# A change to a kernel

A Trainium2 kernel in Tile for eight cores. Each change is traced through the code before it is run; then its result is given, and at the end why.

## The inputs

From the reference program:

~~~python
kernel_name = 'mk_decoder_postln_d1_seqx_r8_ddc8bf'
~~~

The reference program's inputs, by name, type and shape, before any split over the cores:

~~~text
x: bfloat16 [4, 512, 128]
ctx_1024: bfloat16 [4, 77, 128]
L0_attn_W_qkv: bfloat16 [384, 128]
L0_attn_W_o: bfloat16 [128, 128]
L0_xattn_Wq: bfloat16 [128, 128]
L0_xattn_bq: bfloat16 [128]
L0_xattn_Wk: bfloat16 [128, 128]
L0_xattn_bk: bfloat16 [128]
L0_xattn_Wv: bfloat16 [128, 128]
L0_xattn_bv: bfloat16 [128]
L0_xattn_Wo: bfloat16 [128, 128]
L0_xattn_bo: bfloat16 [128]
L0_ffn_Wg: bfloat16 [128, 8]
L0_ffn_W1: bfloat16 [8, 128, 512]
L0_ffn_b1: bfloat16 [8, 512]
L0_ffn_W2: bfloat16 [8, 512, 128]
L0_ffn_b2: bfloat16 [8, 128]
~~~

## The kernel

This version passes the check below. Lines that stand in the diff are not repeated here, as marked.

~~~python
import contextlib
import numpy as np
import concourse.bass as bass
from concourse import mybir
BF = mybir.dt.bfloat16
F32 = mybir.dt.float32
I32 = mybir.dt.int32
ACTF = mybir.ActivationFunctionType
ALU = mybir.AluOpType
AX = mybir.AxisListType
PSUM = bass.MemoryType.PSUM
ET = mybir.EngineType
H, HD, D, E, HID = 16, 8, 128, 8, 512
SK = 77
# ... lines 15 to 20 stand in the diff
        "x": (("core_a", "core_b"), None, None),
        "ctx_1024": (("core_a", "core_b"), None, None),
    }
def _tables():
# ... lines 25 to 38 stand in the diff
        tabf[:, 128 + j] = ((pos % 32) // 8 == j) * HD ** -0.5
    for row in range(16):
        r, j = row // 2, row % 2
        tabf[row, 132] = 4 * (r // 2) + BLKS[r % 2][j]
    return np.ascontiguousarray(tab).astype(ml_dtypes.bfloat16), tabf.astype(np.float32)
def kernel(tc, ins, outs):
    nc = tc.nc
    out = outs[0]
    tab_np, tabf_np = _tables()
    tab_d = nc.inline_tensor(tab_np, name="tab")
    tabf_d = nc.inline_tensor(tabf_np, name="tabf")
# ... lines 50 to 56 stand in the diff
        def fbank(tag, shape, dt=F32, name="f"):
            return ps_f.tile(shape, dt, name=name, tag=tag)
# ... lines 59 to 158 stand in the diff
        nc.gpsimd.tensor_copy(out=pidf[:], in_=pid_i[0:16, :])
        pre = cst.tile([16, 2, 128], BF, name="pre")
        for i, (ct_, add) in enumerate(((-1.0, 0.0), (-3.0, 3.0))):
            a = cst.tile([16, 1], F32, name=f"ordA{i}")
            nc.gpsimd.tensor_scalar(out=a[:], in0=tc_[0:16, :], scalar1=ct_, scalar2=add, op0=ALU.mult, op1=ALU.add)
            b = cst.tile([16, 1], F32, name=f"ordB{i}")
            nc.gpsimd.tensor_scalar(out=b[:], in0=pidf[:], scalar1=2.0, scalar2=a[:], op0=ALU.mult, op1=ALU.add)
            m1 = cst.tile([16, 1], F32, name=f"ordM{i}")
            nc.gpsimd.tensor_scalar(out=m1[:], in0=tabf[0:16, 132:133], scalar1=b[:], scalar2=None, op0=ALU.is_lt)
            pmul(pre[:, i, :], ones[0:16, :], m1[:])
        wgf = cst.tile([128, E], F32, name="wgf")
        nc.gpsimd.tensor_copy(out=wgf[:], in_=wg[:])
        sel = cst.tile([128, 2, 2], BF, name="sel")
# ... lines 172 to 245 stand in the diff
        def heads_out(i):
            pvt, ca, cb, _ = banks[i]
            rl = wk.tile([128, H, 1], F32, name="rl")
            nc.vector.reciprocal(out=rl[:], in_=pvt[:, :, HD:HD + 1])
            at = wk.tile([128, H, HD], BF, name="at")
            nc.vector.tensor_tensor(
                out=at[:], in0=pvt[:, :, 0:HD], in1=rl[:].to_broadcast([128, H, HD]), op=ALU.mult
            )
            mm(cb, at[:].rearrange("p h d -> p (h d)"), ident)
        def guard(pvt, lo, hi, i, n):
            sl = pvt[:, :, lo:hi]
            junk = wk.tile([128, H, hi - lo], BF, name="junk")
            nc.vector.tensor_scalar(
                out=junk[:], in0=sl, scalar1=1e-13, scalar2=0.0, op0=ALU.is_ge, op1=ALU.add, accum_out=good[:, i, n:n + 1]
            )
            nc.vector.tensor_scalar(
                out=junk[:], in0=sl, scalar1=1e13, scalar2=0.0, op0=ALU.is_le, op1=ALU.add,
                accum_out=good[:, i, n + 1:n + 2],
            )
# ... lines 265 to 271 stand in the diff
            mm(ca, woT, aT[:], start=False)
            yield
            sq = wk.tile([128, 128], BF, name="sq")
            nc.scalar.activation(out=sq[:], in_=ca, func=ACTF.Square)
            mm(cb, onesd[:], sq[:])
            caf = wk.tile([128, 128], BF, name="caf")
            nc.vector.tensor_copy(out=caf[:], in_=ca)
            yield
            r = wk.tile([128, 128], F32, name="r")
            nc.scalar.activation(out=r[:], in_=cb, func=ACTF.Ln, bias=epsc[:])
            mm(cb, wqxT, caf[:])
            nc.scalar.activation(out=r[:], in_=r[:], func=ACTF.Exp, scale=-0.5)
            yield
            q = wk.tile([128, 128], F32, name="q")
            nc.vector.tensor_tensor(out=q[:], in0=cb, in1=r[:], op=ALU.mult)
            nc.vector.tensor_scalar(out=qx[i][:], in0=q[:], scalar1=bcf[:, 0:1], scalar2=None, op0=ALU.add)
            yield
            nc.vector.tensor_tensor(out=x1r[i][:], in0=ca, in1=r[:], op=ALU.mult)
            nc.gpsimd.tensor_scalar(
                out=x1r[i][:], in0=x1r[i][:], scalar1=1.0, scalar2=bcf[:, 2:3], op0=ALU.mult, op1=ALU.add
            )
            guard(pvt, HD, HD + 2, i, 0)
        def chain2(i):
            pvt, ca, cb, lgp = banks[i]
            heads_out(i)
            mm(ca, x1r[i][:], identf, stop=False)
            yield
            aT = wk.tile([128, 128], BF, name="aT")
            nc.vector.tensor_copy(out=aT[:], in_=cb)
            mm(ca, aT[:], woxT, start=False)
            yield
            st = wk.tile([128, 6], F32, name="st2")
            nc.vector.bn_stats(out=st[:], in_=ca)
            mv = wk.tile([128, 2], F32, name="mv2")
            nc.vector.bn_aggr(out=mv[:], in_=st[:])
# ... lines 307 to 329 stand in the diff
            s, gp = key
            sc = ps_sc.tile([128, 2, 512], F32, name="sc", tag="sc")
            sc_t[key] = sc
            for gi in range(2):
                g = gp * 2 + gi
                r = slice(32 * g, 32 * g + 32)
                if s in SLOT:
                    ks, qs, _, _ = SLOT[s]
                    mm(sc[:, gi, :], kT[r, ks, :], qbd[r, qs, :, :].rearrange("p j q -> p (j q)"))
                else:
                    for j in range(4):
                        mm(sc[0:SK, gi, j * 128:(j + 1) * 128], kbd[r, j, :], qx[s][r, :], start=(j == 0))
        def X(key):
            s, gp = key
            pr = pp.tile([128, 2, 4, 128], BF, name="pr", tag="pr")
            pr_t[key] = pr
            n = 128 if s in SLOT else SK
            nc.scalar.activation(
# ... lines 348 to 358 stand in the diff
            pr = pr_t.pop(key)
            for gi in range(2):
                for j in range(4):
                    h = (gp * 2 + gi) * 4 + j
                    if s in SLOT:
                        for vslot, blk in SLOT[s][3]:
# ... lines 365 to 379 stand in the diff
        kx0 = cst.tile([128, SK], BF, name="kx0")
        kbd = cst.tile([128, 4, SK], BF, name="kbd")
# ... lines 382 to 401 stand in the diff
                for j in range(4):
                    pmul(kbd[:, j, :], kx0[:], hmask[j])
                nc.vector.tensor_tensor(
# ... lines 405 to 519 stand in the diff
        for i in range(2):
            nc.vector.max(out=mx[:, i, :], in_=lg[:, i, :])
        oh = cst.tile([128, 2, 17], BF, name="oh")
        nc.vector.tensor_tensor(
            out=oh[:, :, 0:16].rearrange("p i (k e) -> p i k e", k=2),
            in0=lg[:].unsqueeze(2).to_broadcast([128, 2, 2, 8]),
            in1=mx[:, :, 0:2].unsqueeze(3).to_broadcast([128, 2, 2, 8]), op=ALU.is_equal,
        )
        gs = cst.tile([128, 2, 2], F32, name="gs")
        nc.vector.tensor_tensor(out=gs[:], in0=good[:, :, 0:2], in1=good[:, :, 2:4], op=ALU.add)
# ... lines 530 to 539 stand in the diff
        with tc.collective(replica_groups=GROUP, shared_outs=[call[:]], sems=1) as cc:
            (recv,) = cc.sems
            inc = cc.remote_dma_broadcast_einops(call[:], ct[:], remote_sem=recv, repeat="R p f -> S (R p) f")
            cc.wait_inc(recv, inc, acquire=[call[:]])
        dm = cst.tile([128, 2, 8], F32, name="dm")
        nc.vector.tensor_tensor(out=dm[:], in0=mx[:], in1=mx[:, :, 0:1].to_broadcast([128, 2, 8]), op=ALU.subtract)
# ... lines 546 to 553 stand in the diff
        nc.vector.reciprocal(out=thn[:], in_=thn[:])
        ez = cst.tile([128, 2, 8], F32, name="ez")
        nc.vector.scalar_tensor_tensor(out=ez[:], in0=th[:], scalar=1.0, in1=thn[:], op0=ALU.add, op1=ALU.mult)
        z = cst.tile([128, 2, 1], F32, name="z")
        nc.vector.reduce_sum(out=z[:], in_=ez[:], axis=AX.X)
        s2 = cst.tile([128, 2, 1], F32, name="s2")
        nc.vector.tensor_tensor(out=s2[:], in0=ez[:, :, 0:1], in1=ez[:, :, 1:2], op=ALU.add)
        den = cst.tile([128, 2, 1], F32, name="den")
        nc.vector.scalar_tensor_tensor(out=den[:], in0=z[:], scalar=1e-9, in1=s2[:], op0=ALU.mult, op1=ALU.add)
        nc.vector.reciprocal(out=den[:], in_=den[:])
        wts = cst.tile([128, 2, 2], F32, name="wts")
        nc.vector.tensor_tensor(out=wts[:], in0=ez[:, :, 0:2], in1=den[:].to_broadcast([128, 2, 2]), op=ALU.mult)
        wo = cst.tile([128, 2, 2, 8], F32, name="wo")
        nc.vector.tensor_tensor(
            out=wo[:], in0=oh[:, :, 0:16].rearrange("p i (k e) -> p i k e", k=2),
# ... lines 569 to 580 stand in the diff
        tot1 = cst.tile([128, 1, E], F32, name="tot1")
        nc.vector.tensor_scalar(out=tot1[:], in0=cp[:, 2:3, 0:8], scalar1=CAP, scalar2=None, op0=ALU.min)
        p2 = cst.tile([128, 2, 2, 8], F32, name="p2")
        nc.vector.tensor_copy(out=p2[:, :, 0, :], in_=cp[:, 0:2, 0:8])
        nc.vector.tensor_tensor(
            out=p2[:, :, 1, :], in0=cp[:, 0:2, 8:16], in1=tot1[:].to_broadcast([128, 2, 8]), op=ALU.add
        )
        kw = cst.tile([128, 2, 2, 8], F32, name="kw")
# ... lines 589 to 624 stand in the diff
            with tc.collective(replica_groups=GROUP, shared_outs=[dst], sems=1) as cc:
                inc = cc.remote_dma_broadcast_einops(
                    dst, mine[:, i, :], remote_sem=cc.sems[0], repeat="R (t w) d -> S t R (w d)", sizes={"w": 2}
                )
                cc.wait_inc(cc.sems[0], inc, acquire=[dst])
            ev = dst.rearrange("t (b u) f -> t b u f", u=2)
# ... lines 631 to 641 stand in the diff
~~~

## The check

Each version is built for the chip and then run in the instruction-level simulator with its race detector on. The run must end, and the outputs must be finite and agree with the reference within bounds. A version can fail by a data race, a semaphore race, a deadlock, NaN or inf, wrong values, a read of memory that it has not written, or a refusal by the build. The simulator fills memory that was never written with NaN and refuses most reads of bytes that still belong to an earlier tile. Tile gives a tile its slot at its first write; tiles of one tag take their slots in the order in which the code first writes them, while other ready work may be reordered; a deadlock over slots is found when the kernel is built.

## Change 1, to the kernel above

~~~diff
--- before.py
+++ after.py
@@ -15,6 +15,7 @@
 CAP = 256.0
 EPS = 1e-5
 BLKS = ((0, 3), (1, 2))
+XBLK = ((0, 2, 3, 1, 3), (1, 0, 1, 0, 2))
 GROUP = [list(range(8))]
 def input_shard_spec():
     return {
@@ -25,14 +26,14 @@
     import ml_dtypes
     slopes = np.array([(2.0 ** -0.5) ** (i + 1) for i in range(H)])
     pos = np.arange(128)
-    tab = np.zeros((128, 3 * 128 + 4 * 32))
-    tab[:, 0:128] = np.eye(128)
-    tab[:, 128:256] = np.eye(128) - 1.0 / 128
-    tab[:, 256:384] = pos[:, None] <= pos[None, :]
-    for kb in range(4):
+    def weights(kb):
         blk = np.ones((128, H, 2))
         blk[:, :, 0] = np.exp(-slopes[None, :] * (kb * 128 + pos)[:, None])
-        tab[:, 384 + kb * 32:416 + kb * 32] = blk.reshape(128, 32)
+        return blk.reshape(128, 32)
+    none = np.zeros((128, 32))
+    wa = [weights(0), none, weights(1), weights(3), weights(2)]
+    wb = [weights(1), weights(0), weights(0), weights(2), none]
+    tab = np.concatenate([np.eye(128) - 1.0 / 128, *wa, *wb], axis=1)
     tabf = np.zeros((128, 128 + 8))
     tabf[:, 0:128] = np.eye(128)
     for j in range(4):
@@ -50,7 +51,8 @@
     with contextlib.ExitStack() as es:
         cst = es.enter_context(tc.tile_pool(name="cst", bufs=1))
         wk = es.enter_context(tc.tile_pool(name="wk", bufs=2))
-        pp = es.enter_context(tc.tile_pool(name="pp", bufs=4))
+        pp = es.enter_context(tc.tile_pool(name="pp", bufs=6))
+        dram = es.enter_context(tc.tile_pool(name="dram", bufs=1, space=bass.MemoryType.DRAM))
         ps_sc = es.enter_context(tc.tile_pool(name="ps_sc", bufs=2, space=PSUM))
         ps_b = es.enter_context(tc.tile_pool(name="ps_b", bufs=1, space=PSUM))
         ps_f = es.enter_context(tc.tile_pool(name="ps_f", bufs=1, space=PSUM))
@@ -59,100 +61,130 @@
         def mm(o, lhsT, rhs, start=True, stop=True):
             nc.tensor.matmul(o, lhsT=lhsT, rhs=rhs, start=start, stop=stop, skip_group_check=True)
         es.enter_context(tc.manual_schedule(engines={ET.PE, ET.Activation, ET.DVE, ET.SP}))
-        nc.scalar.preload_act_table_set("natural_log_exp_and_others")
-        ident_t = cst.tile([128, 128], BF, name="ident")
-        ident = ident_t[:]
-        nc.gpsimd.memset(ident, 1.0)
-        nc.gpsimd.affine_select(
-            out=ident, in_=ident, pattern=[[1, 128]], compare_op=ALU.is_equal, fill=0.0, base=0, channel_multiplier=-1
-        )
+        xs = cst.tile([128, 4, D], BF, name="xs")
+        nc.sync.dma_start(out=xs[:], in_=ins["x"][:, :, :].rearrange("b (p s) d -> p (b s) d", s=4))
         pid_i = cst.tile([128, 1], I32, name="pid_i")
-        nc.sync.dma_start(out=pid_i[:], in_=nc.partition_id_tensor[:, :].bitcast(I32).to_broadcast([128, 1]))
-        xs = cst.tile([128, 4, D], BF, name="xs")
-        nc.sync.dma_start(out=xs[:], in_=ins["x"][:, :, :].rearrange("b (s p) d -> p (b s) d", p=128))
+        nc.scalar.dma_start(out=pid_i[:], in_=nc.partition_id_tensor[:, :].bitcast(I32).to_broadcast([128, 1]))
         wqkv = cst.tile([128, 3, D], BF, name="wqkv")
         nc.scalar.dma_start(out=wqkv[:], in_=ins["L0_attn_W_qkv"][:, :].rearrange("(p s) d -> p s d", s=3))
+        nc.scalar.preload_act_table_set("natural_log_exp_and_others")
         tabf = cst.tile([128, 136], F32, name="tabf")
-        nc.scalar.dma_start(out=tabf[:], in_=tabf_d[:, :])
-        tab = cst.tile([128, 512], BF, name="tab")
+        nc.sync.dma_start(out=tabf[:], in_=tabf_d[:, :])
+        tab = cst.tile([128, 448], BF, name="tab")
         nc.sync.dma_start(out=tab[:], in_=tab_d[:, :])
-        wx = cst.tile([128, 5, D], BF, name="wx")
-        for i, n in enumerate(("L0_attn_W_o", "L0_xattn_Wo", "L0_xattn_Wk", "L0_xattn_Wv", "L0_xattn_Wq")):
-            nc.gpsimd.dma_start(out=wx[:, i, :], in_=ins[n][:, :])
         cx = cst.tile([SK, D], BF, name="cx")
         nc.sync.dma_start(out=cx[:], in_=ins["ctx_1024"][:, :, :].rearrange("b s d -> (b s) d"))
+        wx = cst.tile([128, 5, D], BF, name="wx")
+        w1 = cst.tile([128, E, HID], BF, name="w1")
+        w2 = cst.tile([128, E, 4, D], BF, name="w2")
+        for q in range(2):
+            nc.sync.dma_start(
+                out=w1[:, 4 * q:4 * q + 4, :], in_=ins["L0_ffn_W1"][4 * q:4 * q + 4, :, :].rearrange("e d h -> d e h")
+            )
         bcol = cst.tile([128, 3], BF, name="bcol")
         for i, n in enumerate(("L0_xattn_bq", "L0_xattn_bk", "L0_xattn_bo")):
             nc.sync.dma_start(out=bcol[:, i:i + 1], in_=ins[n][:].unsqueeze(1))
         bvb = cst.tile([SK, D], BF, name="bvb")
         nc.sync.dma_start(out=bvb[:], in_=ins["L0_xattn_bv"][:].unsqueeze(0).to_broadcast([SK, D]))
-        b1t = cst.tile([128, HID], BF, name="b1t")
-        nc.gpsimd.memset(b1t[:], 0.0)
-        nc.sync.dma_start(out=b1t[0:E, :], in_=ins["L0_ffn_b1"][:, :])
-        w1 = cst.tile([128, E, HID], BF, name="w1")
-        w2 = cst.tile([128, E, 4, D], BF, name="w2")
-        for q in range(2):
-            nc.sync.dma_start(
-                out=w1[:, 4 * q:4 * q + 4, :], in_=ins["L0_ffn_W1"][4 * q:4 * q + 4, :, :].rearrange("e d h -> d e h")
-            )
-        b2t = cst.tile([E, D], BF, name="b2t")
-        nc.sync.dma_start(out=b2t[:], in_=ins["L0_ffn_b2"][:, :])
+        b1t = cst.tile([E, HID], BF, name="b1t")
+        nc.sync.dma_start(out=b1t[:], in_=ins["L0_ffn_b1"][:, :])
         wg = cst.tile([128, E], BF, name="wg")
         nc.sync.dma_start(out=wg[:], in_=ins["L0_ffn_Wg"][:, :])
+        zeros = cst.tile([128, 512], BF, name="zeros")
+        nc.vector.memset(zeros[:], 0.0)
+        ident_t = cst.tile([128, 128], BF, name="ident")
+        ident = ident_t[:]
+        ones = cst.tile([128, 128], BF, name="ones")
+        b2f = cst.tile([128, E, D], BF, name="b2f")
+        row0 = cst.tile([128, 128], BF, name="row0")
+        with tc.manual_schedule(engines={ET.Pool}):
+            nc.gpsimd.memset(ident, 1.0)
+            nc.gpsimd.affine_select(
+                out=ident, in_=ident, pattern=[[1, 128]], compare_op=ALU.is_equal, fill=0.0, base=0,
+                channel_multiplier=-1,
+            )
+            for i, n in enumerate(("L0_attn_W_o", "L0_xattn_Wo", "L0_xattn_Wk", "L0_xattn_Wv", "L0_xattn_Wq")):
+                nc.gpsimd.dma_start(out=wx[:, i, :], in_=ins[n][:, :])
+            nc.gpsimd.memset(ones[:], 1.0)
+            nc.gpsimd.memset(b2f[:], 0.0)
+            nc.gpsimd.memset(row0[:], 0.0)
+            nc.gpsimd.memset(row0[0:1, :], 1.0)
+        nc.sync.dma_start(out=b2f[0:1, :, :], in_=ins["L0_ffn_b2"][:, :].unsqueeze(0))
         for q in range(2):
             nc.sync.dma_start(
                 out=w2[:, 4 * q:4 * q + 4, :, :],
                 in_=ins["L0_ffn_W2"][4 * q:4 * q + 4, :, :].rearrange("e (p c) d -> p e c d", p=128),
             )
-        cmat, tri = tab[:, 128:256], tab[:, 256:384]
-        walibi = tab[:, 384:512].rearrange("p (k h c) -> p k h c", k=4, c=2)
+        cmat = tab[:, 0:128]
         identf = tabf[:, 0:128]
         hmask = [tabf[:, 128 + j:129 + j] for j in range(4)]
+        onesd = cst.tile([128, 128], BF, name="onesd")
+        nc.vector.memset(onesd[:], 1.0 / 128)
+        mhalf = cst.tile([128, 2], F32, name="mhalf")
+        nc.vector.memset(mhalf[:], -0.5)
+        epsc = cst.tile([128, 1], F32, name="epsc")
+        nc.vector.memset(epsc[:], EPS)
+        selA = cst.tile([128, 5, 32], BF, name="selA")
+        selD = cst.tile([128, 5, 32], BF, name="selD")
+        for n in range(5):
+            a, b = (ident[:, 32 * XBLK[t][n]:32 * XBLK[t][n] + 32] for t in range(2))
+            nc.vector.tensor_copy(out=selA[:, n, :], in_=a)
+            nc.vector.tensor_tensor(out=selD[:, n, :], in0=b, in1=a, op=ALU.subtract)
         t_i = cst.tile([128, 1], I32, name="t_i")
         nc.vector.tensor_scalar(out=t_i[:], in0=pid_i[:], scalar1=1, scalar2=None, op0=ALU.bitwise_and)
         tc_ = cst.tile([128, 1], F32, name="tcol")
         nc.vector.tensor_copy(out=tc_[:], in_=t_i[:])
         ncol = cst.tile([128, 1], F32, name="ncol")
         nc.vector.tensor_scalar(out=ncol[:], in0=t_i[:], scalar1=-1.0, scalar2=1.0, op0=ALU.mult, op1=ALU.add)
-        idN = cst.tile([128, 128], BF, name="idN")
-        nc.vector.tensor_scalar(out=idN[:], in0=ident, scalar1=ncol[:], scalar2=None, op0=ALU.mult)
-        idT = cst.tile([128, 128], BF, name="idT")
-        nc.vector.tensor_scalar(out=idT[:], in0=ident, scalar1=tc_[:], scalar2=None, op0=ALU.mult)
-        zeros = cst.tile([128, 128], BF, name="zeros")
-        nc.gpsimd.memset(zeros[:], 0.0)
-        ones = cst.tile([128, 128], BF, name="ones")
-        nc.gpsimd.memset(ones[:], 1.0)
-        onesd = cst.tile([128, 128], BF, name="onesd")
-        nc.gpsimd.memset(onesd[:], 1.0 / 128)
-        nonesd = cst.tile([128, 128], BF, name="nonesd")
-        nc.gpsimd.memset(nonesd[:], -1.0 / 128)
-        mhalf = cst.tile([128, 2], F32, name="mhalf")
-        nc.gpsimd.memset(mhalf[:], -0.5)
-        epsc = cst.tile([128, 1], F32, name="epsc")
-        nc.gpsimd.memset(epsc[:], EPS)
+        sx = cst.tile([128, 5, 32], BF, name="sx")
+        nc.vector.scalar_tensor_tensor(
+            out=sx[:], in0=selD[:], scalar=tc_[:], in1=selA[:], op0=ALU.mult, op1=ALU.add
+        )
+        warm = ps_sc.tile([128, 2, 512], F32, name="warm", tag="sc")
+        for n in range(9):
+            mm(warm[:, n % 2, :], zeros[:, 0:128], zeros[:])
+        xT = cst.tile([128, 5, 128], BF, name="xT")
+        wT = cst.tile([128, 3, 128], BF, name="wT")
+        xa = ps_sc.tile([128, 2, 512], F32, name="xa", tag="sc")
+        xav = xa[:, 0, 0:384].rearrange("d (n j s) -> d n j s", n=3, s=4)
+        for s in range(4):
+            mm(xav[:, :, :, s], xs[:, s, :], sx[:, 0:3, :], start=(s == 0))
+        xb = ps_b.tile([128, 512], F32, name="xb", tag="bk0")
+        xbv = xb[:, 0:256].rearrange("d (n j s) -> d n j s", n=2, s=4)
+        for s in range(4):
+            mm(xbv[:, :, :, s], xs[:, s, :], sx[:, 3:5, :], start=(s == 0))
+        nc.vector.tensor_copy(out=xT[:, 0, :], in_=xa[:, 0, 0:128])
+        nc.scalar.copy(out=xT[:, 1:3, :].rearrange("p s q -> p (s q)"), in_=xa[:, 0, 128:384])
+        tpw = fbank("fA", [128, 3, 128], name="tpw")
+        tpv = tpw[:].rearrange("d s q -> d (s q)").rearrange("d (p s) -> d s p", s=3)
+        for i in range(3):
+            mm(tpv[:, i, :], wqkv[:, i, :], ident, start=(i == 0))
+        nc.vector.tensor_copy(out=wT[:, 0:2, :], in_=tpw[:, 0:2, :])
+        nc.scalar.copy(out=xT[:, 3:5, :].rearrange("p s q -> p (s q)"), in_=xb[:, 0:256])
+        qbd = cst.tile([128, 3, 4, 128], BF, name="qbd")
+        kT = cst.tile([128, 4, 128], BF, name="kT")
+        qb = ps_b.tile([128, 512], F32, name="qb", tag="bk1")
+        qc = fbank("fB", [128, 512], name="qc")
+        mm(qb[:, 0:128], wT[:, 0, :], xT[:, 0, :])
+        mm(qc[:, 0:128], wT[:, 1, :], xT[:, 0, :])
+        mm(qc[:, 128:256], wT[:, 0, :], xT[:, 0, :], start=False)
+        def qmask(slot, src, js):
+            n = js[1] - js[0]
+            nc.vector.tensor_tensor(
+                out=qbd[:, slot, js[0]:js[1], :], in0=src.unsqueeze(1).to_broadcast([128, n, 128]),
+                in1=tabf[:, 128 + js[0]:128 + js[1]].unsqueeze(2).to_broadcast([128, n, 128]), op=ALU.mult,
+            )
+        qmask(0, qb[:, 0:128], (0, 3))
+        nc.scalar.copy(out=kT[:, 0, :], in_=qc[:, 0:128])
+        nc.scalar.activation(out=qbd[:, 0, 3, :], in_=qc[:, 128:256], func=ACTF.Copy, scale=hmask[3])
         def pmul(o, src, col):
             nc.gpsimd.tensor_scalar(out=o, in0=src, scalar1=col, scalar2=0.0, op0=ALU.mult, op1=ALU.add)
-        masks = cst.tile([128, 2, 128], BF, name="masks")
-        antit = cst.tile([128, 128], BF, name="antit")
-        nc.gpsimd.tensor_scalar(out=antit[:], in0=tri, scalar1=-1.0, scalar2=1.0, op0=ALU.mult, op1=ALU.add)
-        pmul(masks[:, 0, :], antit[:], tc_[:])
-        nc.gpsimd.tensor_tensor(out=masks[:, 0, :], in0=masks[:, 0, :], in1=tri, op=ALU.add)
         wt = cst.tile([128, 5, H, 2], BF, name="wt")
-        nc.gpsimd.tensor_copy(out=wt[:, 0:2], in_=walibi[:, 0:2])
+        wtv = wt[:].rearrange("p s h c -> p (s h c)")
+        wtb = cst.tile([128, 160], BF, name="wtb")
+        pmul(wtb[:], tab[:, 288:448], tc_[:])
         va = cst.tile([128, 5, H, HD + 2], BF, name="va")
-        nc.gpsimd.tensor_copy(out=va[:, 0, :, HD:HD + 2], in_=wt[:, 0])
-        pmul(wt[:, 2], walibi[:, 1], tc_[:])
-        pmul(wt[:, 3], walibi[:, 2], ncol[:])
-        pmul(masks[:, 1, :], antit[:], ncol[:])
-        nc.gpsimd.tensor_tensor(out=masks[:, 1, :], in0=masks[:, 1, :], in1=tri, op=ALU.add)
-        wa = cst.tile([128, H, 2], BF, name="wa")
-        pmul(wa[:], walibi[:, 2], tc_[:])
-        wb = cst.tile([128, H, 2], BF, name="wb")
-        pmul(wb[:], walibi[:, 3], ncol[:])
-        nc.gpsimd.tensor_tensor(out=wt[:, 4], in0=wa[:], in1=wb[:], op=ALU.add)
-        nc.gpsimd.tensor_copy(out=va[:, 1:5, :, HD:HD + 2], in_=wt[:, 1:5])
         bcf = cst.tile([128, 3], F32, name="bcf")
-        nc.gpsimd.tensor_copy(out=bcf[:, 0:2], in_=bcol[:, 0:2])
         vx = cst.tile([SK, H, HD + 1], BF, name="vx")
         nc.gpsimd.memset(vx[:, :, HD:HD + 1], 1.0)
         pidf = cst.tile([16, 1], F32, name="pidf")
@@ -172,74 +204,49 @@
         nc.gpsimd.memset(sel[:], 0.0)
         nc.gpsimd.memset(sel[:, 0, 0:1], 1.0)
         nc.gpsimd.memset(sel[:, 1, 1:2], 1.0)
-        nc.gpsimd.tensor_scalar(
-            out=b1t[0:E, :], in0=b1t[0:E, :], scalar1=1.0 / 128, scalar2=0.0, op0=ALU.mult, op1=ALU.add
+        csel = cst.tile([128, E * E], BF, name="csel")
+        nc.gpsimd.memset(csel[:], 0.0)
+        nc.gpsimd.memset(csel[:, 0:E * E:E + 1], -1.0 / 128)
+        tri = cst.tile([128, 128], BF, name="tri")
+        nc.gpsimd.affine_select(
+            out=tri[:], in_=ones[:], pattern=[[1, 128]], compare_op=ALU.is_ge, fill=0.0, base=0, channel_multiplier=-1
         )
-        xT = cst.tile([128, 6, 128], BF, name="xT")
-        wT = cst.tile([128, 3, 128], BF, name="wT")
-        xa = ps_sc.tile([128, 2, 512], F32, name="xa", tag="sc")
-        SEL = (
-            (0, 0, ((0, ident),)),
-            (1, 0, ((0, idN[:]), (1, idT[:]))),
-            (0, 1, ((2, idN[:]), (1, idT[:]))),
-            (1, 1, ((3, idN[:]), (1, idT[:]))),
-            (1, 2, ((1, ident),)),
-            (1, 3, ((3, idN[:]), (2, idT[:]))),
-        )
-        for bank_, col, terms in SEL[0:4]:
-            for n, (s, idm) in enumerate(terms):
-                mm(xa[:, bank_, col * 128:(col + 1) * 128], xs[:, s, :], idm, start=(col == 0 and n == 0))
-        nc.vector.tensor_copy(out=xT[:, 0:2, :].rearrange("p s q -> p (s q)"), in_=xa[:, 0, 0:256])
-        nc.scalar.copy(out=xT[:, 2:4, :].rearrange("p s q -> p (s q)"), in_=xa[:, 1, 0:256])
-        tpw = fbank("fA", [128, 3, 128], name="tpw")
-        tpv = tpw[:].rearrange("d s q -> d (s q)").rearrange("d (p s) -> d s p", s=3)
-        for i in range(3):
-            mm(tpv[:, i, :], wqkv[:, i, :], ident, start=(i == 0))
-        nc.vector.tensor_copy(out=wT[:, 0:2, :], in_=tpw[:, 0:2, :])
-        xb = ps_b.tile([128, 512], F32, name="xb", tag="bk0")
-        for col, (s, idm) in ((0, (1, ident)), (1, (3, idN[:])), (1, (2, idT[:]))):
-            mm(xb[:, col * 128:(col + 1) * 128], xs[:, s, :], idm, start=(col == 0))
-        qbd = cst.tile([128, 3, 4, 128], BF, name="qbd")
-        kT = cst.tile([128, 4, 128], BF, name="kT")
-        qk = ps_sc.tile([128, 2, 512], F32, name="qk", tag="sc")
-        kb_ = ps_b.tile([128, 512], F32, name="kb", tag="bk1")
-        mm(kb_[:, 0:256], wT[:, 1, :], xT[:, 0:2, :])
-        for n in range(2):
-            mm(qk[:, n, 0:256], wT[:, 0, :], xT[:, 2:4, :])
-        def qmask(eng, slot, j):
-            o, src = qbd[:, slot, j, :], qk[:, eng, slot * 128:(slot + 1) * 128]
-            if eng == 0:
-                nc.scalar.activation(out=o, in_=src, func=ACTF.Copy, scale=hmask[j])
-            else:
-                nc.vector.tensor_scalar(out=o, in0=src, scalar1=hmask[j], scalar2=None, op0=ALU.mult)
-        nc.vector.tensor_copy(out=kT[:, 0:2, :].rearrange("p s q -> p (s q)"), in_=kb_[:, 0:256])
-        for j in range(2):
-            qmask(0, 0, j)
-            qmask(1, 0, 2 + j)
-        nc.scalar.copy(out=wT[:, 2, :], in_=tpw[:, 2, :])
-        for j in range(2):
-            qmask(0, 1, j)
-            qmask(1, 1, 2 + j)
-        def scale_v(s5, s):
-            nc.vector.tensor_tensor(
-                out=va[:, s5, :, 0:HD], in0=vp[:, s], in1=wt[:, s5, :, 0:1].to_broadcast([128, H, HD]), op=ALU.mult
-            )
-        def late_setup():
-            nc.vector.tensor_copy(out=xT[:, 4:6, :].rearrange("p s q -> p (s q)"), in_=xb[:, 0:256])
-            for n in range(2):
-                mm(qk[:, n, 256:384], wT[:, 0, :], xT[:, 5, :], start=False)
-            nc.vector.tensor_copy(out=wT[:, 2, :], in_=tpw[:, 2, :])
-            mm(kb_[:, 256:512], wT[:, 1, :], xT[:, 4:6, :], start=False)
-            for n, s in enumerate((0, 1, 4, 5)):
-                mm(vp[:, n], xT[:, s, :], wT[:, 2, :], start=(n == 0))
-        vp = fbank("fB", [128, 4, H, HD], name="vp")
+        def late_setup(step):
+            if step == 0:
+                mm(qc[:, 256:384], wT[:, 1, :], xT[:, 1, :], start=False)
+                mm(qb[:, 128:256], wT[:, 0, :], xT[:, 2, :], start=False)
+                nc.vector.tensor_copy(out=kT[:, 1, :], in_=qc[:, 256:384])
+                qmask(1, qb[:, 128:256], (0, 4))
+                nc.vector.tensor_copy(out=wT[:, 2, :], in_=tpw[:, 2, :])
+                nc.vector.scalar_tensor_tensor(
+                    out=wtv, in0=tab[:, 128:288], scalar=ncol[:], in1=wtb[:], op0=ALU.mult, op1=ALU.add
+                )
+                nc.gpsimd.tensor_copy(out=va[:, :, :, HD:HD + 2], in_=wt[:])
+            elif step == 1:
+                vp = fbank("fA", [128, 4, H, HD], name="vp")
+                for n, s in enumerate((0, 1, 3, 4)):
+                    mm(vp[:, n], xT[:, s, :], wT[:, 2, :], start=(n == 0))
+                nc.vector.tensor_tensor(
+                    out=va[:, 0:4, :, 0:HD], in0=vp[:], in1=wt[:, 0:4, :, 0:1].to_broadcast([128, 4, H, HD]), op=ALU.mult
+                )
+                nc.vector.tensor_tensor(
+                    out=va[:, 4, :, 0:HD], in0=vp[:, 1], in1=wt[:, 4, :, 0:1].to_broadcast([128, H, HD]), op=ALU.mult
+                )
+                mm(qb[:, 256:384], wT[:, 0, :], xT[:, 4, :], start=False)
+                mm(qb[:, 384:512], wT[:, 1, :], xT[:, 4, :], start=False)
+                mm(qc[:, 384:512], wT[:, 1, :], xT[:, 3, :], start=False)
+            elif step == 2:
+                nc.vector.tensor_copy(out=kT[:, 3, :], in_=qb[:, 384:512])
+                qmask(2, qb[:, 256:384], (0, 4))
+                nc.vector.tensor_copy(out=kT[:, 2, :], in_=qc[:, 384:512])
         def bank(i, width):
             t = ps_b.tile([128, 512], F32, name=f"bk{i}", tag=f"bk{i}")
             return t[:, 0:H * width].rearrange("p (h c) -> p h c", h=H), t[:, 160:288], t[:, 288:416], t[:, 416:424]
         good = cst.tile([128, 2, 4], F32, name="good")
         x1r = [cst.tile([128, 128], F32, name=f"x1r{i}") for i in range(2)]
         u = cst.tile([128, 2, 128], BF, name="u")
-        acc = [cst.tile([128, D], F32, name=f"acc{i}") for i in range(2)]
+        x2 = [cst.tile([128, D], F32, name=f"x2{i}") for i in range(2)]
+        x2t = [cst.tile([128, D], F32, name=f"x2t{i}") for i in range(2)]
         qx = [cst.tile([128, 128], BF, name=f"qx{i}") for i in range(2)]
         lg = cst.tile([128, 2, E], F32, name="lg")
         banks = [None, None]
@@ -265,7 +272,7 @@
         def chain1(i):
             pvt, ca, cb, _ = banks[i]
             heads_out(i)
-            mm(ca, cmat, xT[:, 2 if i == 0 else 5, :], stop=False)
+            mm(ca, cmat, xT[:, 0 if i == 0 else 4, :], stop=False)
             yield
             aT = wk.tile([128, 128], BF, name="aT")
             nc.vector.tensor_copy(out=aT[:], in_=cb)
@@ -307,23 +314,22 @@
             rs = wk.tile([128, 1], F32, name="rs")
             nc.vector.tensor_scalar(out=mv[:, 1:2], in0=mv[:, 1:2], scalar1=EPS, scalar2=None, op0=ALU.add)
             nc.gpsimd.tensor_tensor(out=rs[:], in0=mv[:, 1:2], in1=mhalf[:, 0:1], op=ALU.pow)
-            nc.vector.tensor_scalar(out=acc[i][:], in0=ca, scalar1=rs[:], scalar2=None, op0=ALU.mult)
-            yield
-            nc.tensor.transpose(cb, acc[i][:], identf)
+            nc.vector.tensor_scalar(out=x2[i][:], in0=ca, scalar1=rs[:], scalar2=None, op0=ALU.mult)
+            yield
+            nc.tensor.transpose(cb, x2[i][:], identf)
             yield
             nc.vector.tensor_scalar(out=u[:, i, :], in0=cb, scalar1=1.0, scalar2=None, op0=ALU.add)
-            x2t = wk.tile([128, 128], F32, name="x2t")
-            nc.vector.tensor_copy(out=x2t[:], in_=cb)
-            yield
-            mm(lgp, x2t[:], wgf[:])
+            nc.vector.tensor_copy(out=x2t[i][:], in_=cb)
+            yield
+            mm(lgp, x2t[i][:], wgf[:])
             nc.vector.tensor_copy(out=lg[:, i, :], in_=lgp)
             guard(pvt, HD, HD + 1, i, 2)
         SLOT = {
-            "A": (0, 0, masks[:, 0, :], ((0, 0),)),
-            "B": (1, 1, masks[:, 1, :], ((2, 0), (3, 1))),
-            "C": (0, 2, None, ((0, 1),)),
-            "D": (2, 2, None, ((1, 1),)),
-            "E": (3, 2, tri, ((4, 1),)),
+            "A": (0, 0, True, ((0, 0),)),
+            "B": (1, 1, False, ((1, 0), (4, 1))),
+            "C": (0, 2, False, ((0, 1),)),
+            "D": (2, 2, False, ((2, 1),)),
+            "E": (3, 2, True, ((3, 1),)),
         }
         sc_t, pr_t = {}, {}
         def S(key):
@@ -348,11 +354,11 @@
                 out=pr[0:n].rearrange("p a j q -> p a (j q)"), in_=sc_t.pop(key)[0:n], func=ACTF.Exp
             )
         def M(key):
-            mk = SLOT[key[0]][2]
-            if mk is not None:
+            if SLOT[key[0]][2]:
                 flat = pr_t[key][:].rearrange("p a j q -> p (a j) q")
-                nc.vector.tensor_tensor(
-                    out=flat, in0=flat, in1=mk.unsqueeze(1).to_broadcast([128, 8, 128]), op=ALU.mult
+                nc.gpsimd.affine_select(
+                    out=flat, in_=flat, pattern=[[0, 8], [1, 128]], compare_op=ALU.is_ge, fill=0.0, base=0,
+                    channel_multiplier=-1,
                 )
         def P(key):
             s, gp = key
@@ -365,15 +371,6 @@
                             mm(banks[blk][0][:, h, :], pr[:, gi, j, :], va[:, vslot, h, :], start=False, stop=False)
                     else:
                         mm(banks[s][0][:, h, :], pr[0:SK, gi, j, :], vx[:, h, :], start=False, stop=False)
-        w1f = cst.tile([128, E, 4, 128], BF, name="w1f")
-        def fold(e):
-            v = fbank("fA" if e % 2 == 0 else "fB", [128, HID], name="v")
-            mm(v[:], nonesd[:], w1[:, e, :], stop=False)
-            mm(v[:], ident[:, e:e + 1].to_broadcast([128, 128]), b1t[:], start=False)
-            nc.vector.tensor_tensor(
-                out=w1f[:, e].rearrange("d c p -> d p c"), in0=v[:].rearrange("d (p c) -> d p c", c=4),
-                in1=w1[:, e, :].rearrange("d (p c) -> d p c", c=4), op=ALU.add,
-            )
         wxT = cst.tile([128, 5, 128], BF, name="wxT")
         woT, woxT, wkxT, wvxT, wqxT = (wxT[:, i, :] for i in range(5))
         cT = cst.tile([128, SK], BF, name="cT")
@@ -382,20 +379,21 @@
         xt = {}
         def cross_setup(step):
             if step == 0:
-                tx = fbank("fA", [128, 4, 128], name="tx")
+                tx = fbank("fB", [128, 4, 128], name="tx")
                 for i in range(4):
                     mm(tx[:, i, :], wx[:, i, :], cmat if i < 2 else ident, start=(i == 0))
                 nc.vector.tensor_copy(out=wxT[:, 0:4, :], in_=tx[:])
             elif step == 1:
-                tx2 = fbank("fB", [128, 512], name="tx2")
+                tx2 = fbank("fA", [128, 512], name="tx2")
                 mm(tx2[:, 0:SK], cx[:], ident[0:SK, 0:SK])
                 mm(tx2[:, 128:256], wx[:, 4, :], ident, start=False)
                 mm(tx2[:, 256:257], cmat, bcol[:, 2:3], start=False)
                 nc.vector.tensor_copy(out=cT[:], in_=tx2[:, 0:SK])
                 nc.vector.tensor_copy(out=wqxT, in_=tx2[:, 128:256])
                 nc.vector.tensor_copy(out=bcf[:, 2:3], in_=tx2[:, 256:257])
+                nc.gpsimd.tensor_copy(out=bcf[:, 0:2], in_=bcol[:, 0:2])
             elif step == 2:
-                kv = fbank("fA", [128, 512], name="kv")
+                kv = fbank("fB", [128, 512], name="kv")
                 mm(kv[:, 0:SK], wkxT, cT[:])
                 mm(kv[0:SK, 128:256], cT[:], wvxT, start=False)
                 nc.vector.tensor_scalar(out=kx0[:], in0=kv[:, 0:SK], scalar1=bcf[:, 1:2], scalar2=None, op0=ALU.add)
@@ -405,115 +403,148 @@
                     out=vx[:, :, 0:HD], in0=kv[0:SK, 128:256].rearrange("p (h d) -> p h d", h=H),
                     in1=bvb[:].rearrange("p (h d) -> p h d", h=H), op=ALU.add,
                 )
-        SELF = [(s, gp) for s in "ABCED" for gp in range(2)]
+        w1f = cst.tile([128, E, 4, 128], BF, name="w1f")
+        v8 = cst.tile([E, HID], BF, name="v8")
+        vb = cst.tile([128, E, HID], BF, name="vb")
+        fold_t = {}
+        def colsum(e):
+            if e == 0:
+                fold_t["v"] = fbank("fA", [E, HID], name="v")
+            mm(fold_t["v"][:], csel[:, E * e:E * e + E], w1[:, e, :], start=(e == 0), stop=(e == E - 1))
+        def bias_rows():
+            nc.vector.scalar_tensor_tensor(
+                out=v8[:], in0=b1t[:], scalar=1.0 / 128, in1=fold_t["v"][:], op0=ALU.mult, op1=ALU.add
+            )
+            vd = dram.tile([E, HID], BF, name="vd")
+            nc.sync.dma_start(out=vd[:], in_=v8[:])
+            for q in range(2):
+                nc.sync.dma_start(
+                    out=vb[:, 4 * q:4 * q + 4, :], in_=vd[4 * q:4 * q + 4, :].unsqueeze(0).to_broadcast([128, 4, HID])
+                )
+        def fold(e, eng):
+            eng.tensor_tensor(
+                out=w1f[:, e].rearrange("d c p -> d p c"), in0=vb[:, e, :].rearrange("d (p c) -> d p c", c=4),
+                in1=w1[:, e, :].rearrange("d (p c) -> d p c", c=4), op=ALU.add,
+            )
+        SELF = [(s, gp) for s in "ABECD" for gp in range(2)]
         SEQ = SELF + [(0, 0), (0, 1)]
+        LATE = {0: [], 1: [], 2: [0], 3: [2, 1], 4: [3], 5: [4], 6: [5], 7: [6], 8: [7], 9: [8]}
         S(SEQ[0])
+        late_setup(0)
         S(SEQ[1])
-        late_setup()
-        scale_v(0, 0)
         c_lo = c_hi = None
         for n, key in enumerate(SELF):
             X(key)
-            if n == 0:
+            S(SEQ[n + 2])
+            if n in (4, 5, 6, 7):
+                next(c_lo)
+            M(key)
+            if n in (0, 1):
+                late_setup(n + 1)
+            if n == 1:
                 banks[0] = bank(0, HD + 2)
-                mm(banks[0][0], zeros[:], va[:, 0], stop=False)
-            S(SEQ[n + 2])
-            if n in (4, 5, 6, 7, 8):
-                next(c_lo, None)
-            M(key)
-            if n == 0:
-                scale_v(2, 1)
-                scale_v(3, 1)
-                for j in range(4):
-                    qmask(1, 2, j)
-                nc.vector.tensor_copy(out=kT[:, 2:4, :].rearrange("p s q -> p (s q)"), in_=kb_[:, 256:512])
+                mm(banks[0][0], zeros[:, 0:128], va[:, 0], stop=False)
                 banks[1] = bank(1, HD + 2)
-                mm(banks[1][0], zeros[:], va[:, 0], stop=False)
-            if n == 1:
-                scale_v(4, 3)
-                scale_v(1, 2)
-                cross_setup(0)
-            if n in (2, 3):
+                mm(banks[1][0], zeros[:, 0:128], va[:, 0], stop=False)
+            if n in (1, 2, 3):
                 cross_setup(n - 1)
-            P(key)
+            for m in LATE[n]:
+                P(SELF[m])
             if n == 3:
+                P(SELF[3])
+                LATE[4] = []
                 c_lo = chain1(0)
                 next(c_lo)
-            if n in (4, 6, 7, 8):
-                fold((4, 6, 7, 8).index(n))
+            if n in (5, 6, 7, 8):
+                colsum(2 * (n - 5))
+                colsum(2 * (n - 5) + 1)
+            if n == 8:
+                bias_rows()
         for _ in c_lo:
             pass
+        P(SELF[9])
+        c_hi = chain1(1)
+        next(c_hi)
         banks[0] = bank(0, HD + 1)
-        mm(banks[0][0], zeros[0:SK, :], vx[:], stop=False)
-        c_hi = chain1(1)
-        next(c_hi)
+        mm(banks[0][0], zeros[0:SK, 0:128], vx[:], stop=False)
         X((0, 0))
         next(c_hi)
         P((0, 0))
-        fold(4)
-        next(c_hi)
         X((0, 1))
+        next(c_hi)
         next(c_hi)
         P((0, 1))
         next(c_hi)
         S((1, 0))
         S((1, 1))
+        c_lo = chain2(0)
+        next(c_lo)
         for _ in c_hi:
             pass
         banks[1] = bank(1, HD + 1)
-        mm(banks[1][0], zeros[0:SK, :], vx[:], stop=False)
-        c_lo = chain2(0)
-        next(c_lo)
+        mm(banks[1][0], zeros[0:SK, 0:128], vx[:], stop=False)
         X((1, 0))
         next(c_lo)
-        fold(5)
+        next(c_lo)
         P((1, 0))
         X((1, 1))
+        nc.scalar.preload_act_table_set("gelu_apprx_tanh_and_others")
         next(c_lo)
-        fold(6)
         next(c_lo)
         P((1, 1))
-        nc.scalar.preload_act_table_set("gelu_apprx_tanh_and_others")
-        next(c_lo)
         c_hi = chain2(1)
         next(c_hi)
-        hT_t = {}
+        for e in range(5):
+            fold(e, nc.gpsimd)
+        fold(5, nc.vector)
+        hT_t, ys, hp_t = {}, {}, {}
         def L1(i, p):
             hp = ps_sc.tile([128, 2, 4, 128], F32, name="hp", tag="sc")
             for n in range(2):
                 for c in range(4):
                     mm(hp[:, n, c, :], w1f[:, 2 * p + n, c, :], u[:, i, :], start=(c == 0))
+            hp_t[i, p] = hp
+        def G(i, p):
             hT = pp.tile([128, 2, 4, 128], BF, name="hT", tag="hT")
-            nc.scalar.activation(out=hT[:], in_=hp[:], func=ACTF.Gelu_apprx_tanh)
+            nc.scalar.activation(out=hT[:], in_=hp_t.pop((i, p))[:], func=ACTF.Gelu_apprx_tanh)
             hT_t[i, p] = hT
-        ys = {}
+        def open_y(i, h, pool, tag):
+            y = pool.tile([128, 4, D], F32, name=f"y{i}{h}", tag=tag)
+            mm(y[:], row0[:], b2f[:, 4 * h:4 * h + 4, :], stop=False)
+            ys[i, h] = y
         def L2(i, p):
             hT = hT_t.pop((i, p))
             y = ys[i, p // 2]
             for n in range(2):
-                col = (2 * p + n) % 4
                 for c in range(4):
-                    mm(y[:, col, :], hT[:, n, c, :], w2[:, 2 * p + n, c, :], start=(col == 0 and c == 0))
-        def mix(i, p):
-            for n in range(2):
-                e = 2 * p + n
-                nc.vector.scalar_tensor_tensor(
-                    out=acc[i][:], in0=ys[i, p // 2][:, e % 4, :], scalar=comb[:, i, e:e + 1], in1=acc[i][:],
-                    op0=ALU.mult, op1=ALU.add,
-                )
+                    mm(y[:, (2 * p + n) % 4, :], hT[:, n, c, :], w2[:, 2 * p + n, c, :], start=False)
+        def mix(i, e0, n):
+            t = wk.tile([128, n, D], BF, name=f"mix{n}")
+            c0 = e0 % 4
+            nc.vector.tensor_tensor(
+                out=t[:], in0=ys[i, e0 // 4][:, c0:c0 + n, :],
+                in1=comb[:, i, e0:e0 + n].unsqueeze(2).to_broadcast([128, n, D]), op=ALU.mult,
+            )
+            for k in range(n):
+                mm(accp[i], ident, t[:, k, :], start=False)
         L1(0, 0)
-        next(c_hi)
-        fold(7)
+        G(0, 0)
         for _ in c_lo:
             pass
-        ys[0, 0] = ps_b.tile([128, 4, D], F32, name="ylo", tag="bk0")
-        next(c_hi)
+        next(c_hi)
+        open_y(0, 0, ps_b, "bk0")
+        open_y(0, 1, ps_f, "fA")
         L1(0, 1)
+        G(0, 1)
+        fold(6, nc.vector)
+        fold(7, nc.vector)
         next(c_hi)
         L2(0, 0)
         next(c_hi)
+        L1(0, 2)
+        G(0, 2)
+        next(c_hi)
         next(c_hi, None)
-        L1(0, 2)
         for _ in c_hi:
             pass
         mx = cst.tile([128, 2, 8], F32, name="mx")
@@ -530,10 +561,11 @@
         nc.vector.tensor_tensor(out=gs[:, :, 0:1], in0=gs[:, :, 0:1], in1=gs[:, :, 1:2], op=ALU.add)
         nc.vector.tensor_scalar(out=oh[:, :, 16:17], in0=gs[:, :, 0:1], scalar1=95.5, scalar2=None, op0=ALU.is_lt)
         rt = fbank("fB", [128, 512], name="rt")
-        ct_p, cp, cbp = rt[0:2, 16:33], rt[:, 64:160].rearrange("p (i k) -> p i k", i=3), rt[0:E, 160:416]
-        yb = rt[:, 160:416].rearrange("p (i d) -> p i d", i=2)
+        ct_p, cp = rt[0:2, 0:17], rt[:, 32:128].rearrange("p (i k) -> p i k", i=3)
+        accp = [rt[:, 128:256], rt[:, 256:384]]
+        mm(rt[:], zeros[:, 0:128], zeros[:], stop=False)
         for i in range(2):
-            mm(ct_p, sel[:, i, :], oh[:, i, :], start=(i == 0), stop=(i == 1))
+            mm(ct_p, sel[:, i, :], oh[:, i, :], start=False)
         ct = cst.tile([2, 17], BF, name="ct")
         nc.vector.tensor_copy(out=ct[:], in_=ct_p)
         call = cst.tile([16, 17], BF, name="call")
@@ -546,8 +578,12 @@
         th = cst.tile([128, 2, 8], F32, name="th")
         nc.scalar.activation(out=th[:], in_=dm[:], func=ACTF.Tanh, scale=0.5)
         L2(0, 1)
-        ys[0, 1] = fbank("fA", [128, 4, D], name="ylo2")
         L1(0, 3)
+        G(0, 3)
+        for i in range(2):
+            mm(accp[i], x2t[i][:], identf, start=False)
+        for i in range(2):
+            mm(cp[:, i, 0:16], tri[:], oh[:, i, 0:16], start=False)
         L2(0, 2)
         thn = cst.tile([128, 2, 8], F32, name="thn")
         nc.vector.tensor_scalar(out=thn[:], in0=th[:], scalar1=-1.0, scalar2=1.0, op0=ALU.mult, op1=ALU.add)
@@ -569,12 +605,12 @@
             in1=wts[:].unsqueeze(3).to_broadcast([128, 2, 2, 8]), op=ALU.mult,
         )
         L1(1, 0)
+        G(1, 0)
         L2(0, 3)
-        ys[1, 0] = ps_b.tile([128, 4, D], F32, name="yhi", tag="bk1")
+        open_y(1, 0, ps_b, "bk1")
         L1(1, 1)
+        G(1, 1)
         L2(1, 0)
-        for i in range(2):
-            mm(cp[:, i, 0:16], tri, oh[:, i, 0:16], start=(i == 0), stop=False)
         for i in range(2):
             mm(cp[:, i, 0:16], pre[:, i, :], call[:, 0:16], start=False)
         mm(cp[:, 2, 0:17], ones[0:16, :], call[:], start=False)
@@ -589,36 +625,27 @@
         nc.vector.scalar_tensor_tensor(out=kw[:], in0=p2[:], scalar=CAP, in1=wo[:], op0=ALU.is_le, op1=ALU.mult)
         comb = cst.tile([128, 2, E], F32, name="comb")
         nc.vector.tensor_tensor(out=comb[:], in0=kw[:, :, 0, :], in1=kw[:, :, 1, :], op=ALU.add)
-        combb = cst.tile([128, 2, E], BF, name="combb")
-        nc.vector.tensor_copy(out=combb[:], in_=comb[:])
-        for i in range(2):
-            mm(cbp[:, 128 * i:128 * i + 128], combb[:, i, :], ident, start=(i == 0))
-        cbT = cst.tile([E, 2, 128], BF, name="cbT")
-        nc.vector.tensor_copy(out=cbT[:].rearrange("p i d -> p (i d)"), in_=cbp)
         L1(1, 2)
+        G(1, 2)
+        mix(0, 0, 4)
         L2(1, 1)
-        for i in range(2):
-            mm(yb[:, i, :], cbT[:, i, :], b2t[:], start=(i == 0))
-        for i in range(2):
-            nc.vector.tensor_tensor(out=acc[i][:], in0=yb[:, i, :], in1=acc[i][:], op=ALU.add)
-        for p in range(4):
-            mix(0, p)
+        open_y(1, 1, ps_b, "bk0")
+        mix(0, 4, 4)
         L1(1, 3)
-        ys[1, 1] = fbank("fB", [128, 4, D], name="yhi2")
-        L2(1, 2)
+        G(1, 3)
         every = cst.tile([128, 8, 2 * D], BF, name="every")
         ov = out.rearrange("b (k t w) d -> t b k (w d)", t=64, w=2)
         mine = cst.tile([128, 2, D], BF, name="mine")
         def finish_norm(i):
             st = wk.tile([128, 6], F32, name="st")
-            nc.vector.bn_stats(out=st[:], in_=acc[i][:])
+            nc.vector.bn_stats(out=st[:], in_=accp[i])
             mv = wk.tile([128, 2], F32, name="mv")
             nc.vector.bn_aggr(out=mv[:], in_=st[:])
             rs = wk.tile([128, 1], F32, name="rsf")
             nc.vector.tensor_scalar(out=mv[:, 1:2], in0=mv[:, 1:2], scalar1=EPS, scalar2=None, op0=ALU.add)
             nc.gpsimd.tensor_tensor(out=rs[:], in0=mv[:, 1:2], in1=mhalf[:, 0:1], op=ALU.pow)
             nc.vector.tensor_scalar(
-                out=mine[:, i, :], in0=acc[i][:], scalar1=mv[:, 0:1], scalar2=rs[:], op0=ALU.subtract, op1=ALU.mult
+                out=mine[:, i, :], in0=accp[i], scalar1=mv[:, 0:1], scalar2=rs[:], op0=ALU.subtract, op1=ALU.mult
             )
         def send(i):
             dst = every[64 * i:64 * i + 64]
@@ -631,11 +658,11 @@
             for t in range(2):
                 (nc.sync if t == 0 else nc.scalar).dma_start(out=ov[:, :, BLKS[t][i], :], in_=ev[:, :, t, :])
         finish_norm(0)
-        mix(1, 0)
-        mix(1, 1)
+        mix(1, 0, 4)
+        L2(1, 2)
+        mix(1, 4, 2)
         L2(1, 3)
-        mix(1, 2)
-        mix(1, 3)
+        mix(1, 6, 2)
         finish_norm(1)
         send(0)
         send(1)
~~~

### Trace

1. The diff, in order.
 - Tables: `XBLK` is added; `tab` becomes 128+160+160 = 448 columns.
 - Pools: `pp` goes to 6 buffers and a DRAM pool `dram` is added.
 - Loads are reordered: `xs` becomes `(p s)`, `b2f` and `row0` are new, and Pool gets a nested manual schedule.
 - Projection setup: `sx`, `warm`, `xa`, `xb`, `qb` (bk1) and `qc` (fB).
 - `late_setup` becomes three steps; new `csel` and `tri`; `x2` and `x2t` replace `acc`.
 - `SLOT` is renumbered, and M moves to `affine_select` on Pool.
 - The fold goes through `colsum`, `bias_rows`, the DRAM tile `vd`, and `vb`.
 - The loop order is changed with `LATE`, and the generator steps shift.
 - The expert sum moves to PSUM `accp` inside `rt` (fB), with biases from `open_y`.

2. Token selection. Does the new `xs` layout still give ordered blocks? `xs[p,s]` holds token 4p+s, and block b is p = 32b..32b+31. `mm(xav[:, :, :, s], xs[:, s, :], sx[:, 0:3, :], start=(s == 0))` writes column 128n+4j+s, so each slot is in natural token order. Only s=0 clears the bank. By the Trainium skill's PSUM page, a matmul without the first flag overwrites where bits are clear, so s=1..3 land on their own columns. `sx` is `selD*t + selA`, giving t=0: blocks 0,2,3,1,3 and t=1: 1,0,1,0,2. Every column of 0:384 and 0:256 is written before the copies read it.

3. Does SLOT agree with these? kT slots are xT 0,1,3,4 and qbd slots are xT 0,2,4.
 - A is the diagonal of the low block.
 - B at t=0 is key 2, query 3: `va[1]` has weight `none`, `va[4]` weights(2), into bank 1. At t=1 it is key 0, query 1: `va[1]` weights(0) into bank 0, `va[4]` `none`.
 - C is key 0 / query 3 or key 1 / query 2.
 - D is key 1 / query 3 or key 0 / query 2, with weights(1) or weights(0).
 - E is the high diagonal, weights(3) or (2).
 
 `vp` takes xT 0,1,3,4, and `va[4]` takes `vp[:, 1]` = xT1, matching B. Coverage is exact for both parities.

4. Masks. `affine_select` with pattern `[[0, 8], [1, 128]]` and multiplier -1 keeps q-k >= 0, which equals the old `pos[:,None] <= pos[None,:]`. `pr` is in SBUF, legal for Pool. `tri` is made the same way from `ones`.

5. Order of writes to kT, qbd and va. `S(SEQ[0])` needs slot 0, written by `qmask(0, ..., (0,3))`, the ACT copy for j=3 and the kT copy. At n=0 `S(SEQ[2])` = B needs slot 1, made in `late_setup(0)`. At n=2 `S` of E needs kT 3 and qbd 2; step 2 ran at n=1. The bank openers at n=1 read `va[:, 0]`: columns 8:10 come from step 0 and 0:8 from step 1. All written first.

6. PSUM slots by tag.
 - fA: tpw, vp, tx2, v, y01. tpw's last read is in step 0, before vp in step 1; v is read in `bias_rows` at n=8.
 - fB: qc, tx, kv, rt. qc's last read is step 2 at n=1, just before `cross_setup(0)`.
 - bk0: xb, two attention banks, y00, y11. y11 opens after `mix(0, 0, 4)` has read y00.
 - bk1: qb, two banks, y10.
 - sc: warm, xa, then scores, with each X before the S two ahead, then the `hp` tiles of L1, each read by its G before the next L1.
 
 Four banks for sc, two for bk, two for f: eight. No tile is written while an earlier one still has a later reader in program order, so no slot cycle appears.

7. Late P. At n=2 P(0); at n=3 P(2), P(1), then P(3), and `LATE[4] = []`. Bank 0 takes A and B only, so `chain1(0)` starts complete. n=5..9 does 4..8, and P(9) follows the loop before `chain1(1)`. At most three or four `pr` tiles live at once, against six.

8. Generators. `chain1` has five yields. c_lo: one at n=3, four at n=4..7, so `qx[0]` exists before S((0,0)) at n=8. c_hi: one, then after X((0,0)), two after X((0,1)), one after P((0,1)): five, and `qx[1]` is written before S((1,0)). `chain2(0)` also gets five and is drained before y00 opens. `chain2(1)` gets five and is drained before routing. No bare `next` runs past the end. The gelu table loads after the last Exp, X((1,1)).

9. Fold. `csel[:, 0:64:9]` puts -1/128 at column e of slice e, so `v` row e is minus the column mean and other rows add zero; `start` is only at e=0. `v8` adds b1/128, and the DMA to `vd` and back is a DRAM tile dependency. Does the order close? The DMA page of the Trainium skill says two DMAs on one queue are not ordered without the completion semaphore; `vd` is a pool tile, so Tile records its write and reads and issues those waits. `vb` adds in the same form as before, now rounded to bf16. That error, summed over 128 rows, is near the size of rounding `w1f` itself. Folds 0..4 on Pool, 5 and then 6, 7 on DVE all precede the L1 that needs them; Pool touches only SBUF there.

10. Biases. `row0` is one on partition 0 only, `b2f` is zero except row 0, so `open_y` puts b2 of each expert in y with the first flag, 512 columns. L2 adds with `start=False`. Then comb*(y+b2) matches the removed `yb` path. The `b2f` DMA follows a Pool memset on the same tile, a tracked overwrite.

11. `rt`. `mm(rt[:], zeros[:, 0:128], zeros[:], stop=False)` opens all 512 columns at zero with bits set. Does any later matmul there clear the bank? ct_p, cp and accp all pass `start=False`, and ranges 0:17, 32:128, 128:256, 256:384 are disjoint. `mm(accp[i], x2t[i][:], identf, start=False)` gives x2 back. The DVE reads of ct_p, cp and accp share this bank with PE writes; Tile orders two engines on one bank of one tensor.

12. Mix. y00 is read after L2(0,0) and (0,1); y01 after (0,2), (0,3); y10 after (1,0), (1,1); y11 in halves after (1,2) and (1,3). The third four-wide `t` reuses a slot whose matmuls are already earlier on PE. `finish_norm` reads accp with SBUF scalars: one PSUM tensor input, legal.

13. Space: `pp` is 2 tags of 6 x 2 KiB = 24 KiB, `vb` adds 8 KiB and `b2f` 2 KiB; growth is small. The nested `manual_schedule` for Pool depends on builder behaviour not printed; nothing inside it waits on a later instruction.

14. Weighing: no fault was followed to a failure. The riskiest new access is `accp` sharing one bank with routing sums, closed by the zero matmul plus `start=False` everywhere after it. Residual doubt is in the nested schedule and bf16 rounding. The forecast is a pass.

Verdict before the run: it passes the check (chance of passing: 84 in 100).

### Result

The version passed the check.

## Why change 1 passed

A near version read memory that it had not written, or went out of bounds:

~~~text
concourse.bass_interp.WorkerFailure: Worker process crashed during simulation: 1 (exit code 1), 2 (exit code 1), 3 (exit code 1), 4 (exit code 1), 5 (exit code 1), 6 (exit code 1), 7 (exit code 1), 8 (exit code 1)
Worker 1 raised RuntimeError: Attempt to read data for psum tensor rt_742 (id: 35) accessed memory that's potentially conflicting with
- kv_360 (line 60, id: 18)
(The other workers' errors are in this exception's `raised`, and on stderr.)
~~~

From that version to this one:

~~~diff
--- before.py
+++ after.py
@@ -564,6 +564,7 @@
         ct_p, cp = rt[0:2, 0:17], rt[:, 32:128].rearrange("p (i k) -> p i k", i=3)
         accp = [rt[:, 128:256], rt[:, 256:384]]
+        mm(rt[:], zeros[:, 0:128], zeros[:], stop=False)
         for i in range(2):
-            mm(ct_p, sel[:, i, :], oh[:, i, :], start=(i == 0), stop=(i == 1))
+            mm(ct_p, sel[:, i, :], oh[:, i, :], start=False)
         ct = cst.tile([2, 17], BF, name="ct")
         nc.vector.tensor_copy(out=ct[:], in_=ct_p)
~~~

The easiest place to break is `rt`, which takes the fB bank that `kv` held before. Routing counts, `cp` and the two `accp` sums all share that bank, and `mm(accp[i], x2t[i][:], identf, start=False)` and the `cp` matmuls pass `start=False`. The line that keeps it right is `mm(rt[:], zeros[:, 0:128], zeros[:], stop=False)`: with the default `start=True` it writes all 128 partitions and 512 columns of `rt` before anything else, so every byte belongs to `rt`, holds zero and has its bit set.

The near version lacks that line and opens the bank with `mm(ct_p, sel[:, i, :], oh[:, i, :], start=(i == 0), stop=(i == 1))`, an output of 2 partitions by 17 columns. Its message names `rt_742` conflicting with `kv_360`. The message does not name the access; likely an accumulating matmul on `cp` or `accp` outside that small block. The Trainium skill's PSUM page says a first-flag matmul clears bits over the bank in the quadrants its output touches, here partitions 0 to 31 only. On a chip, in partitions 32 to 127, the columns whose bits `kv` left set would likely have accumulated onto `kv`'s values (not run).

The trace in hindsight. The forecast was right, and step 11 decided it: the zero matmul opens all 512 columns and every later matmul in `rt` passes `start=False`. The near version's message bears that out.

Step 7 is loose, though not wrong, at "At most three or four `pr` tiles live at once". At n=3, X of `SELF[3]` is written before any of P(2), P(1), P(3), so the peak is three: `SELF[1]`, `SELF[2]`, `SELF[3]`.

Step 12 leaves the mix tags implicit: `mix4` is used for three tiles and `mix2` for two, which fits its reuse remark.

Step 13 rested on a guess about the nested `manual_schedule`; the pass settles that the build accepts it. The bf16 rounding doubt is settled only for these inputs and bounds.

To carry over. When several accumulations share a PSUM bank that an earlier tile used, check that the matmul opening it touches every 32-partition quadrant that later `start=False` matmuls touch (and, on columns that it shares with them, every partition), and that none of them clears the bits again.
